# A change to a kernel

A Trainium2 kernel in raw Bass. Each change is traced through the code before it is run; then its result is given, and at the end why.

## The inputs

From the reference program:

~~~python
kernel_name = 'mk_gnn_preln_d4_gnn_r8_81ebe8'
~~~

The reference program's inputs, by name, type and shape:

~~~text
x: float32 [12500, 64]
src: int32 [212500]
dst: int32 [212500]
edge_attr_64: float32 [212500, 64]
edge_weight: float32 [212500]
L0_gnn_weight: float32 [16, 64]
L0_gnn_gamma: float32 [64]
L0_gnn_beta: float32 [64]
L1_gnn_weight: float32 [64, 64]
L1_gnn_bias: float32 [64]
L2_gnn_W1: float32 [64, 64]
L2_gnn_b1: float32 [64]
L2_gnn_W2: float32 [64, 64]
L2_gnn_b2: float32 [64]
L3_gnn_u: float32 [16, 64]
L3_gnn_W1a: float32 [128, 64]
L3_gnn_g1a: float32 [64]
L3_gnn_b1a: float32 [64]
L3_gnn_W1b: float32 [64, 64]
L3_gnn_g1b: float32 [64]
L3_gnn_b1b: float32 [64]
L3_gnn_W2a: float32 [192, 64]
L3_gnn_g2a: float32 [64]
L3_gnn_b2a: float32 [64]
L3_gnn_W2b: float32 [64, 64]
L3_gnn_g2b: float32 [64]
L3_gnn_b2b: float32 [64]
~~~

## The kernel

This version passes the check below. Parts that the changes do not touch are left out, as marked.

~~~python
from contextlib import ExitStack
import concourse.bass as bass
from concourse import mybir
F32 = mybir.dt.float32
BF16 = mybir.dt.bfloat16
I32 = mybir.dt.int32
I16 = mybir.dt.int16
ALU = mybir.AluOpType
ACT = mybir.ActivationFunctionType
AX = mybir.AxisListType.X
ENG = mybir.EngineType
P = 128
N = 12500
E = 212500
D = 64
NB = -(-N // P)
NP = NB * P
LAST = N - (NB - 1) * P
NT = -(-E // P)
VALID = E - (NT - 1) * P
CH = 16
RING = 128
CHUNKS = RING // CH
UNIT = RING
TP = -(-NT // UNIT) * UNIT
ROUNDS = TP // UNIT
PAD = NP
LAG = 96
KS = TP + LAG
assert NT + NB - 1 <= KS
KC = -(-KS // P)
TS = 1760
assert TS >= E // P + 1 + NB and TS % 160 == 0
TRASH = TS * P
TSS = TS + -(-(TP * P - E) // P)
KT = -(-TS // P)
LEAST = -(-E // P)
BODY = 160
BODIES = TS // BODY
CB = 8
DEEP = 5
NOWHERE = NP - 1
LOW = 1e30
TAIL = 32
LOADS = 48
SLACK = 32
EARLY = SLACK - 4
PAIRS_EARLY = 56
BANK_COUNT = 8
BANK = 512
SPARE = NB + 2
# ... lines 52 to 57 stand in the diff
GROUPS = Q // GP
# ... lines 59 to 65 stand in the diff
ROWS = ("l1_bias", "g1a", "b1a", "g1b", "b1b")
class Memory:
    pass
SERIAL = []
def new_semaphore(nc, name):
    SERIAL.append(name)
    return nc.alloc_semaphore(name=f"{name}_{len(SERIAL)}")
def sems(nc, *names):
    return {n: new_semaphore(nc, n) for n in names}
def ring(nc, name, n):
    return [new_semaphore(nc, f"{name}{i}_") for i in range(n)]
def node_rows(ap, lo, hi):
    return ap[lo * P:hi * P, :].rearrange("(b p) f -> p b f", p=P)
def allocate(nc, ctx):
    def sb(name, shape, dt=F32):
        return ctx.enter_context(nc.sbuf_tensor(name, shape, dt))
    def dram(name, shape, dt=F32):
        return nc.dram_tensor(name, shape, dt).ap()
    m = Memory()
# ... lines 85 to 91 stand in the diff
    half = SPARE * D
    m.support = m.both[:, 0:half]
    m.row_ring = arena[:, half:half + RING * D].bitcast(I16)
    m.pair_ring = [arena[:, half + RING * D + i * (CH // 2 * P):half + RING * D + (i + 1) * (CH // 2 * P)] for i in range(2)]
    top = BOTH + EXT
    m.z_ring = arena[:, top:top + RING * D]
    m.out_ring = arena[:, top + RING * D:top + RING * D + 2 * CH * REC]
    at = BANK_COUNT * 3 * RW
    m.part_sums = arena[:, 0:at].rearrange("p (b f) -> p b f", b=BANK_COUNT)
    m.rings = arena[:, at:at + 3 * DEEP * CB * REC]
    at += 3 * DEEP * CB * REC
    m.onehot16 = arena[:, at:at + DEEP * CB * P // 2].bitcast(BF16).rearrange("p (c f s) -> p c f s", c=DEEP, s=CB)
    at += DEEP * CB * P // 2
    m.numbers16 = arena[:, at:at + CB * P // 2].bitcast(BF16).rearrange("p (f s) -> p f s", s=CB)
# ... lines 106 to 113 stand in the diff
    m.fourth_recs = arena[:, at:at + 5 * CB * REC]
    m.fourth_ring = arena[:, at + 5 * CB * REC:at + 5 * CB * REC + 40 * RW]
    assert at + 5 * CB * REC + 40 * RW <= top
    m.onehot8 = m.work[:, 0:4 * CB * P].rearrange("p (c s f) -> p c s f", c=4, s=CB)
    m.together = (m.ext[:, 0:GP * P], m.ext[:, GP * P:2 * GP * P])
    m.turned = (m.ext[:, 2 * GP * P:3 * GP * P], m.ext[:, 3 * GP * P:4 * GP * P])
    m.signs, m.wu = m.ext[:, TP:TP + P], m.ext[0:D, TP + P:TP + 2 * P]
# ... lines 121 to 126 stand in the diff
    m.dst = tables[:, 0, :]
    m.plan = sb("target_plan", [P, KC * P], I32)
    m.sorted_block = m.plan[96:97, :]
    m.sorted_bank = sb("sorted_bank", [P, KC * P], I32)
    m.tiles_upto = sb("tiles_upto", [P, NB], I32)
    m.last_tile = sb("last_tile", [P, NB], I32)
    m.blank_record = sb("blank_record", [P, REC])
    m.sorted_i = sb("sorted_i", [P, 2, KT], I32)
    m.idx = sb("idx", [P, RING], I32)
# ... lines 136 to 138 left out
    m.onehot = sb("onehot", [P, 4, P])
# ... lines 140 to 143 left out
    m.row = {n: sb(f"row_{n}", [P, D]) for n in ROWS}
    m.valid, m.twice, m.u0 = sb("valid", [P, 1]), sb("twice", [P, 1]), sb("u0", [D, 1])
    m.share = sb("share", [P, 1])
    m.zero = sb("zero", [P, P])
# ... lines 148 to 152 left out
    m.block_base = sb("block_base", [P, SPARE])
    m.block_part = sb("block_part", [P, SPARE])
    m.dout = sb("degree_out", [P, NB])
    m.din = sb("degree_in", [P, NB])
# ... lines 157 to 163 left out
    m.banks = ctx.enter_context(nc.psum_tensor("banks", [P, 8 * 512], F32))
    m.psum = [m.banks[:, i * 512:(i + 1) * 512] for i in range(8)]
# ... lines 166 to 172 left out
def constants(nc, m):
    with ExitStack() as ctx:
        s = sems(nc, "iotas", "blank")
        block = ctx.enter_context(nc.Block())
        @block.gpsimd
        def _(pool):
# ... lines 179 to 185 left out
            pool.wait_ge(s["blank"], 4)
            g.affine_select(out=m.ident[:, :], in_=m.ident[:, :], compare_op=ALU.not_equal, fill=1.0,
                            base=0, pattern=[[-1, P]], channel_multiplier=1)
            g.affine_select(out=m.upto[:, :], in_=m.ones[:, :], compare_op=ALU.is_gt, fill=0.0,
                            base=0, pattern=[[1, P]], channel_multiplier=-1)
            for shift in (-D, 0, D):
                part = g.affine_select(out=m.fold[:, :], in_=m.fold[:, :], compare_op=ALU.not_equal, fill=1.0,
                                       base=shift, pattern=[[-1, P]], channel_multiplier=1)
# ... lines 194 to 196 left out
        def _(dve):
            v = nc.vector
            v.memset(m.ident[:, :], 0.0).then_inc(s["blank"], 1)
            v.memset(m.ones[:, :], 1.0).then_inc(s["blank"], 1)
            v.memset(m.fold[:, :], 0.0).then_inc(s["blank"], 1)
            v.memset(m.x[:, NB - 1, :], 0.0).then_inc(s["blank"], 1)
# ... lines 203 to 212 left out
def plan_edges(nc, m, a):
    with ExitStack() as ctx:
        s = sems(nc, "src_in", "dst_in", "ew_in", "flat_in", "ends_in", "x_in", "numbers", "rows16", "rows_out", "index", "target",
                 "index_out", "keys", "tiles", "plan_out", "plan_in", "narrow", "bias", "less", "less_act", "halved", "hist",
                 "summed", "tiles_of", "upto_known", "blank", "lane", "ended", "rows", "filled", "cleared", "loaded", "u_done")
        sb = lambda name, shape, dt=F32: ctx.enter_context(nc.sbuf_tensor(name, shape, dt))
# ... lines 219 to 229 left out
        base = sb("base", [P, BUCKETS])
# ... lines 231 to 258 left out
            sp.wait_ge(s["tiles"], 5)
# ... lines 260 to 300 left out
        def _(dve):
# ... lines 302 to 319 left out
            v.sem_inc(s["index"], 1)
# ... lines 321 to 328 left out
            def rows(done):
                blk, tile, slot = (rows_i[:, r, :] for r in range(3))
# ... lines 331 to 344 left out
            rows("tiles")
# ... lines 346 to 385 left out
            v.tensor_copy(blk, ended[:, :]).then_inc(s["rows"], 1)
            dve.wait_ge(s["rows"], 1)
            v.tensor_scalar(bank, blk, BANK_COUNT - 1, None, ALU.bitwise_and).then_inc(s["rows"], 1)
# ... lines 389 to 399 left out
            nc.tensor.matmul(m.psum[0][:, 0:BUCKETS], m.upto[:, :], hist[:, :], start=True, stop=True).then_inc(s["summed"], 1)
            nc.tensor.matmul(m.psum[1][0:NB, 0:1], hist[:, 0:NB], m.ones[:, 0:1], start=True, stop=True).then_inc(s["summed"], 1)
# ... lines 402 to 404 left out
def layer_norm(nc, m, degrees=None, table=None, copy=None):
    with ExitStack() as ctx:
# ... lines 407 to 409 left out
        to = h if table is None else centred
# ... lines 411 to 466 left out
def group_of(array, group, lo=0, hi=GP, width=D):
    stride = array.shape[2]
# ... lines 469 to 471 left out
def after(u, n=0):
# ... lines 473 to 475 left out
def in_pairs(engine, units, body, lead=None):
# ... lines 477 to 489 left out
    rows = to.rearrange("p (b f) -> p b f", f=D)
# ... lines 491 to 493 left out
def node_product(nc, m, sources, weight, put, rows=None, low_beyond=False):
# ... lines 495 to 588 left out
def settle(engine):
    engine.nop(nofuse=True)
# ... lines 591 to 594 left out
def ahead(k, n):
    return k + 1 + n
def group(nc, engine, plan, row, k, most):
    return run_values(nc, engine, plan[32 * row:32 * row + 1, bass.ds(k, 8)], most)
def scatter_by_source(nc, m, a):
    with ExitStack() as ctx:
        s = sems(nc, "blank", "onehot", "z", "z_added", "cleared", "counted", "placed", "moved", "idx", "scaled", "row", "hid")
        rows_in = ring(nc, "rows_in", CHUNKS)
        attr_in = ring(nc, "attr_in", 2)
# ... lines 604 to 610 left out
        before = LAG - RING
        numbers = m.psum[4][:, 0:BUCKETS]
# ... lines 613 to 619 left out
        def _(sp):
            def rows(i, c):
# ... lines 622 to 624 left out
            def attr(i, c):
                sp.dma_start(m.pair_ring[c % 2], a["attr_pairs"][:, bass.ds(i * (half * P) + c * (CH // 2 * P), CH // 2 * P)]
                             ).then_inc(attr_in[c % 2], 16)
            def both(i, c):
# ... lines 629 to 653 left out
        def _(dve):
# ... lines 655 to 658 left out
            v.tensor_copy(numbers, m.iota_row[:, 0:BUCKETS]).then_inc(s["blank"], 1)
# ... lines 660 to 663 left out
            v.sem_inc(s["idx"], 2)
            v.sem_inc(s["onehot"], EARLY)
            v.sem_inc(s["z_added"], SLACK)
            def beats(i, first, rank):
                blocks, slots = {}, {}
# ... lines 669 to 676 left out
                def count(j):
                    t = i * RING + j
                    dve.wait_ge(s["placed"], t + LAG + EARLY + 1)
                    v.scalar_tensor_tensor(m.counters[:, :], numbers, m.bucket[:, bass.ds(t, 1)],
                                           m.counters[:, :], ALU.is_equal, ALU.add).then_inc(s["counted"], 1)
                def aim(c):
                    h, to = c % 2 * CH, c % 4 * CH
# ... lines 684 to 691 left out
                    v.scalar_tensor_tensor(m.idx[:, to:to + CH], lane, float(TSS), tile, ALU.mult, ALU.add).then_inc(s["idx"], 1)
# ... lines 693 to 703 left out
                def add(j):
# ... lines 705 to 726 left out
        def _(pe):
            pe.sem_inc(s["z"], SLACK)
            def beats(i, first, with_pairs):
                blocks = {}
                for j in range(first, RING):
                    k = i * RING + LAG + j
                    if (LAG + j) % 8 == 0:
                        blocks.update(enumerate(group(nc, ENG.PE, m.plan, 0, k, SPARE - 1), j))
                    if with_pairs and j % 2 == 0:
                        q, n = i * half + j // 2, j // 2
                        c = j // CH
                        if j % CH == 0:
                            pe.wait_ge(attr_in[c % 2], i * (8 * CHUNKS) + c // 2 * 16 + 16)
                        pe.wait_ge(s["row"], q + 1 - since_last(n) + PAIRS_EARLY)
                        nc.tensor.matmul(m.psum[bank_of(n)][:, 0:P], m.pair_ring[c % 2][:, n % 8 * P:(n % 8 + 1) * P],
                                         m.w_pair[:, :], start=True, stop=True).then_inc(s["hid"], 1)
                    pe.wait_ge(s["onehot"], ahead(k, EARLY))
                    pe.wait_ge(s["z_added"], ahead(k - 4, SLACK))
                    nc.tensor.matmul(m.psum[j % 4][:, 0:D], m.onehot[:, j % 4, :], m.support[:, bass.ds(blocks[j] * D, D)],
                                     start=True, stop=True).then_inc(s["z"], 1)
# ... lines 747 to 750 left out
        def _(act):
            a_ = nc.scalar
            act.sem_inc(s["row"], PAIRS_EARLY)
            def pairs(i, first=False):
                for n in range(half):
                    j, q = 2 * n, i * half + n
                    t = i * RING + j
                    slot = j % (2 * CH)
                    z = m.z_ring[:, j * D:(j + 2) * D]
                    act.wait_ge(s["z_added"], t + 1 + NB + SLACK)
                    for e in range(2):
# ... lines 762 to 764 left out
                        done = a_.activation(out[:, slot + e, 0:D], z[:, e * D:(e + 1) * D], ACT.Copy,
# ... lines 766 to 773 left out
            for b in range(NB):
                if b % 8 == 0:
                    last = run_values(nc, ENG.Activation, m.last_tile[0:1, b:min(b + 8, NB)], TS - 1)
# ... lines 777 to 781 left out
        def _(pool):
            pool.wait_ge(s["filled"], 16 * NB)
            with pool.Fori(0, ROUNDS) as i:
                for j in range(RING):
                    slot = j % (2 * CH)
# ... lines 787 to 791 left out
                    nc.gpsimd.indirect_dma_start(m.sorted, bass.IndirectOffsetOnAxis(ap=m.idx[:, j % (4 * CH):j % (4 * CH) + 1], axis=0),
                                                 m.out_ring[:, slot * REC:(slot + 1) * REC], None).then_inc(scattered[slot], 16)
            for done in scattered:
                pool.wait_ge(done, 16 * (TP // (2 * CH)))
def sum_by_source(nc, m, sums):
    with ExitStack() as ctx:
        s = sems(nc, "blank", "lanes", "rest", "lo", "onehot", "room", "summed", "copied", "evacuated", "halfway", "whole", "dst_in")
# ... lines 799 to 801 left out
        width = 3 * RW
# ... lines 803 to 807 left out
        tiles = lambda c: slice(c % DEEP * CB, c % DEEP * CB + CB)
# ... lines 809 to 812 left out
        def _(sp):
            sp.dma_start(m.dst, m.dst_kept).then_inc(s["dst_in"], 16)
            with sp.Fori(0, BODIES) as i:
                for c in range(chunks):
                    n = i * chunks + c
                    sp.wait_ge(s["summed"], n * CB + CB)
                    settle(sp)
                    sp.dma_start(m.rings[:, c % DEEP * CB * REC:(c % DEEP + 1) * CB * REC],
                                 records[:, bass.ds(i * (BODY * REC) + c * (CB * REC), CB * REC)]).then_inc(rec_in[c % DEEP], 16)
                    last = bounded_values(nc, ENG.SP, m.sorted_block[:, bass.ds(n * CB + CB - 1, 1)], NB)[0]
                    sp.wait_ge(s["evacuated"], last + 1)
# ... lines 824 to 826 left out
        def _(dve):
            v = nc.vector
            v.memset(m.banks[:, :], 0.0).then_inc(s["blank"], 1)
            v.tensor_copy(m.numbers16[:, :, :], m.iota_row[:, :].unsqueeze(2).to_broadcast([P, P, CB])).then_inc(s["blank"], 1)
            v.sem_inc(s["rest"], 1)
            dve.wait_ge(s["blank"], 2)
            v.sem_inc(s["evacuated"], BANK_COUNT)
            with dve.Fori(0, BODIES) as i:
                for c in range(chunks):
                    n = i * chunks + c
                    dve.wait_ge(rec_in[c % DEEP], arrived(i, c))
                    dve.wait_ge(s["summed"], n * CB + CB)
                    lanes = m.lanes16[:, c % DEEP, :]
                    v.tensor_copy(lanes.unsqueeze(2), rings[:, 0, tiles(c), REC_LANE:REC_LANE + 1]).then_inc(s["lanes"], 1)
                    v.tensor_tensor(value(c, 1), value(c, 0), part(c, 0), ALU.subtract).then_inc(s["rest"], 1)
                    dve.wait_ge(s["lanes"], n + 1)
                    v.tensor_tensor(m.onehot16[:, c % DEEP, :, :], m.numbers16[:, :, :],
                                    lanes.unsqueeze(1).to_broadcast([P, P, CB]), ALU.is_equal).then_inc(s["onehot"], 1)
# ... lines 845 to 847 left out
        def _(pe):
            pe.sem_inc(s["summed"], early)
            with pe.Fori(0, BODIES) as i:
                for c in range(chunks):
                    n = i * chunks + c
                    banks = run_values(nc, ENG.PE, m.sorted_bank[0:1, bass.ds(n * CB, CB)], (BANK_COUNT - 1) * BANK)
                    pe.wait_ge(s["room"], n * CB + CB)
                    pe.wait_ge(s["onehot"], n + 1)
                    pe.wait_ge(s["lo"], n + 1)
                    settle(pe)
                    for j in range(CB):
                        parts = upper[:, :, c % DEEP * CB + j, 0:RW, 1]
                        to = m.banks[:, bass.ds(banks[j], width)].rearrange("p (n f) -> p n f", n=3)
                        nc.tensor.matmul(to, m.onehot16[:, c % DEEP, :, j], parts,
                                         start=False, stop=False, skip_group_check=True).then_inc(s["summed"], 1)
        @block.scalar
        def _(act):
            a = nc.scalar
            act.sem_inc(s["whole"], BANK_COUNT)
            for b in range(NB):
                if b % 8 == 0:
                    ends = bounded_values(nc, ENG.Activation, m.tiles_upto[0:1, b:min(b + 8, NB)], TS)
                act.wait_ge(s["summed"], ends[b % 8] + early)
                act.wait_ge(s["whole"], b + 1)
                settle(act)
                a.activation(m.part_sums[:, b % BANK_COUNT, :], m.banks[:, bank_of(b)], ACT.Copy).then_inc(s["copied"], 1)
                act.wait_ge(s["copied"], b + 1)
                a.activation(m.banks[:, bank_of(b)], m.zero[:, 0:1].to_broadcast([P, width]), ACT.Copy).then_inc(s["evacuated"], 1)
        @block.gpsimd
        def _(pool):
            g = nc.gpsimd
            for b in range(NB):
                hi, mid, lo = (m.part_sums[:, b % BANK_COUNT, n * RW:(n + 1) * RW] for n in range(3))
                pool.wait_ge(s["copied"], b + 1)
                settle(pool)
                g.tensor_tensor(sums[:, b, :], hi, mid, ALU.add).then_inc(s["halfway"], 1)
                pool.wait_ge(s["halfway"], b + 1)
                g.tensor_tensor(sums[:, b, :], sums[:, b, :], lo, ALU.add).then_inc(s["whole"], 1)
            pool.wait_ge(s["whole"], BANK_COUNT + NB)
# ... lines 887 to 942 stand in the diff
                                targets[:, bass.ds(tiles[j], 1)], ALU.add, ALU.is_equal).then_inc(s["onehot"], 1)
            def add_block(base, j, blocks):
# ... lines 945 to 965 stand in the diff
            def add_bias(block_no):
                part = flat_x[:, bass.ds(block_no * D, SHARE * D)].rearrange("p (b f) -> p b f", f=D)
                v.tensor_tensor(part, part, m.row["l1_bias"][:, :].unsqueeze(1).to_broadcast([P, SHARE, D]), ALU.add)
            if layer == 1:
                add_bias(ROUNDS * SHARE)
# ... lines 971 to 1040 stand in the diff
        def _(pool):
            with pool.Fori(0, ROUNDS) as i:
# ... lines 1043 to 1049 stand in the diff
                    nc.gpsimd.indirect_dma_start(slot(j), None, m.table,
                                                 bass.IndirectOffsetOnAxis(ap=m.idx[:, j:j + 1], axis=0)
                                                 ).then_inc(gathered[j % 32], 16)
def gather_by_source(nc, m):
    with ExitStack() as ctx:
        s = sems(nc, "blank", "taken", "onehot", "summed", "added", "sum", "message", "gram_done", "copied")
        rec_in = ring(nc, "rec_in", 5)
        block = ctx.enter_context(nc.Block())
        GRAM = 4
        lanes, scale = m.psum[7][:, 0:P], m.psum[7][:, P:P + D]
        hid_of = lambda n: m.psum[5 + n % 2][:, :].rearrange("p (s f) -> p s f", f=D)
        SLOTS = 5 * CB
        gathered = ring(nc, "gathered", SLOTS)
# ... lines 1063 to 1066 left out
        slots = m.fourth_ring.rearrange("p (s f) -> p s f", f=RW)
        tiles = lambda c: slice(c % 5 * CB, c % 5 * CB + CB)
        arrived = lambda i, c: i * (chunks // 5 * 16) + c // 5 * 16 + 16
        landed = lambda i, j: i * (BODY // SLOTS * 16) + j // SLOTS * 16 + 16
        @block.sync
        def _(sp):
            with sp.Fori(0, BODIES) as i:
                for c in range(chunks):
                    sp.wait_ge(s["sum"], i * BODY + c * CB + CB)
                    settle(sp)
                    sp.dma_start(m.fourth_recs[:, c % 5 * CB * REC:(c % 5 + 1) * CB * REC],
                                 records[:, bass.ds(i * (BODY * REC) + c * (CB * REC), CB * REC)]).then_inc(rec_in[c % 5], 16)
        @block.vector
        def _(dve):
            v = nc.vector
            v.sem_inc(s["sum"], SLOTS)
            v.sem_inc(s["added"], SLOTS)
            v.memset(m.sums, 0.0).then_inc(s["blank"], 1)
            v.memset(slots[:, :, D:RW], 1.0).then_inc(s["blank"], 1)
# ... lines 1086 to 1088 left out
            def prepare(i, c):
# ... lines 1090 to 1093 left out
                dve.wait_ge(s["summed"], n * CB + (SLOTS - 3 * CB))
                v.tensor_tensor(m.onehot8[:, c % 4, :, :], lanes.unsqueeze(1).to_broadcast([P, CB, P]),
                                rec[:, tiles(c), REC_LANE:REC_LANE + 1].to_broadcast([P, CB, P]),
                                ALU.is_equal).then_inc(s["onehot"], 1)
                dve.wait_ge(s["taken"], n + 1)
            def add_hid(i, j):
                dve.wait_ge(gathered[j % SLOTS], landed(i, j))
                to = slots[:, j % SLOTS, 0:D]
                v.tensor_tensor(to, to, hid_of(j // CB)[:, j % CB, :], ALU.add).then_inc(s["sum"], 1)
            def add_block(i, j, blocks):
                k = i * BODY + j
                dve.wait_ge(s["summed"], ahead(k, SLOTS))
                dve.wait_ge(s["added"], k + SLOTS)
                rows = m.both[:, bass.ds(blocks[j] * RW, RW)]
                v.tensor_tensor(rows[:, 0:D], rows[:, 0:D], m.psum[j % 4][:, 0:D], ALU.add).then_inc(s["added"], 1)
            with dve.Fori(0, BODIES) as i:
                blocks = []
# ... lines 1111 to 1119 left out
        def _(pe):
            pe.sem_inc(s["summed"], SLOTS)
            nc.tensor.matmul(m.psum[GRAM][0:D, 0:RW], m.zero[:, 0:D], m.zero[:, 0:RW], start=True, stop=False, skip_group_check=True)
            pe.wait_ge(s["blank"], 2)
            with pe.Fori(0, BODIES) as i:
                for j in range(BODY):
                    k, c = i * BODY + j, j // CB
                    pe.wait_ge(s["message"], k + 1)
                    row = slots[:, j % SLOTS, :]
                    nc.tensor.matmul(m.psum[GRAM][0:D, 0:RW], row[:, 0:D], row, start=False, stop=False, skip_group_check=True)
                    if j % CB == 0:
                        pe.wait_ge(s["onehot"], i * chunks + c + 1)
                    pe.wait_ge(s["added"], ahead(k - 4, SLOTS))
                    nc.tensor.matmul(m.psum[j % 4][:, 0:D], m.onehot8[:, c % 4, j % CB, :], row[:, 0:D],
                                     start=True, stop=True).then_inc(s["summed"], 1)
            nc.tensor.matmul(m.psum[GRAM][0:D, 0:RW], m.zero[:, 0:D], m.zero[:, 0:RW], start=False, stop=True,
                             skip_group_check=True).then_inc(s["gram_done"], 1)
        @block.scalar
        def _(act):
            with act.Fori(0, BODIES) as i:
                for j in range(BODY):
                    act.wait_ge(s["sum"], ahead(i * BODY + j, SLOTS))
                    row = slots[:, j % SLOTS, 0:D]
# ... lines 1143 to 1156 left out
def bounded_values(nc, engine, ap, most):
    _, values = nc.values_load_multi_w_load_instructions(ap, engines=(engine,), min_val=0, max_val=most)
    return values
def load_parameters(sp, m, a, loaded):
# ... lines 1161 to 1164 left out
    rows = {"l1_bias": a["l1_bias"], "g1a": a["g1a"], "b1a": a["b1a"], "g1b": a["g1b"], "b1b": a["b1b"]}
    n = 0
    def load(to, frm):
        sp.dma_start(to, frm).then_inc(loaded, 16)
        return 1
    column = lambda t: t.rearrange("(p a) -> p a", a=1)
    for name, frm in columns.items():
        n += load(m.col[name][0:D, :], column(frm)) + load(m.col[name][D:P, :], column(frm))
    for name, frm in rows.items():
# ... lines 1174 to 1177 left out
    for name, frm in squares.items():
# ... lines 1179 to 1195 left out
def columns_of(nc, m, terms, to, func=ACT.Copy, bias=None, stats=False):
    T = len(terms)
    assert T <= 2
    units = GROUPS * T
    with ExitStack() as ctx:
# ... lines 1201 to 1215 left out
        def _(pe):
            def turn(i, n):
# ... lines 1218 to 1220 left out
                for b, (lo, hi) in enumerate(BANKS):
                    for q in range(lo, hi):
                        last = nc.tensor.transpose(m.psum[n % 2 * 2 + b][:, (q - lo) * P:(q - lo + 1) * P],
# ... lines 1224 to 1269 left out
def product_of_columns(nc, m, frm, weight, to, bias=None, norm=None, stats=False):
    with ExitStack() as ctx:
# ... lines 1272 to 1274 left out
        def _(pe):
            def body(i, n):
# ... lines 1277 to 1280 left out
                for b, (lo, hi) in enumerate(BANKS):
                    rows = m.together[n][:, lo * P:hi * P] if norm is not None else frm[:, bass.ds(g * (GP * P) + lo * P, (hi - lo) * P)]
# ... lines 1283 to 1311 left out
def add_columns(nc, m, frm, norm=None, out=None):
    with ExitStack() as ctx:
        s = sems(nc, "brought", "turned", "put", "stored")
        block = ctx.enter_context(nc.Block())
        if norm is None:
            @block.gpsimd
            def _(pool):
                def body(i, n):
# ... lines 1320 to 1322 left out
                    nc.gpsimd.tensor_copy(m.together[n], frm[:, bass.ds(g * (GP * P), GP * P)]).then_inc(s["brought"], 1)
# ... lines 1324 to 1346 left out
        def _(pe):
            def body(i, n):
# ... lines 1349 to 1351 left out
                for b, (lo, hi) in enumerate(BANKS):
                    for q in range(lo, hi):
                        last = nc.tensor.transpose(m.psum[n * 2 + b][:, (q - lo) * P:(q - lo + 1) * P],
                                                   m.together[n][:, q * P:(q + 1) * P], m.ident[:, :])
                    last.then_inc(s["turned"], 1)
# ... lines 1357 to 1359 left out
        def _(dve):
            def body(i, n):
                g = 2 * i + n
                for b, (lo, hi) in enumerate(BANKS):
                    dve.wait_ge(s["turned"], after(g, b + 1))
                    x = group_of(m.x, g, lo, hi)
                    nc.vector.tensor_tensor(x, x, m.psum[n * 2 + b][:, 0:(hi - lo) * P].rearrange("p (b f) -> p b f", f=D),
                                            ALU.add).then_inc(s["put"], 1)
            in_pairs(dve, GROUPS, body)
def batch_norm(nc, m, gamma, beta):
    with ExitStack() as ctx:
        s = sems(nc, "step", "folded", "rooted")
# ... lines 1372 to 1376 left out
        def _(dve):
# ... lines 1378 to 1380 left out
            v.tensor_tensor(c[0], mv[:, 0:1], m.share[:, :], ALU.mult).then_inc(s["step"], 1)
            dve.wait_ge(s["folded"], 1)
            v.tensor_copy(c[1], m.psum[0][:, 0:1]).then_inc(s["step"], 1)
            dve.wait_ge(s["step"], 3)
            v.tensor_tensor(c[2], mv[:, 0:1], c[1], ALU.subtract).then_inc(s["step"], 1)
            dve.wait_ge(s["step"], 4)
            v.tensor_tensor(c[2], c[2], c[2], ALU.mult).then_inc(s["step"], 1)
            dve.wait_ge(s["step"], 5)
            v.tensor_tensor(c[2], c[2], mv[:, 1:2], ALU.add).then_inc(s["step"], 1)
            dve.wait_ge(s["step"], 6)
            v.tensor_tensor(c[0], c[2], m.share[:, :], ALU.mult).then_inc(s["step"], 1)
            dve.wait_ge(s["folded"], 2)
            v.tensor_scalar(c[3], m.psum[1][:, 0:1], EPS, None, ALU.add).then_inc(s["step"], 1)
# ... lines 1394 to 1407 left out
        def _(act):
            act.wait_ge(s["step"], 8)
            nc.scalar.activation(c[4], c[3], ACT.Sqrt).then_inc(s["rooted"], 1)
def finish_second_layer(nc, m):
    with ExitStack() as ctx:
        s = sems(nc, "step", "rooted")
        block = ctx.enter_context(nc.Block())
        work = m.work[:, 0:NB * D].rearrange("p (b f) -> p b f", b=NB)
# ... lines 1416 to 1422 stand in the diff
            v.reciprocal(m.stat[:, :], m.stat2[:, :]).then_inc(s["step"], 1)
            dve.wait_ge(s["step"], 3)
            v.tensor_tensor(work, m.pair[:, :, 0:D], m.stat[:, :].unsqueeze(2).to_broadcast([P, NB, D]),
                            ALU.mult).then_inc(s["step"], 1)
            dve.wait_ge(s["step"], 4)
            v.tensor_tensor(m.x[:, :, :], m.x[:, :, :], work, ALU.add)
        @block.scalar
        def _(act):
            act.wait_ge(s["step"], 2)
            nc.scalar.activation(m.stat2[:, :], m.stat[:, :], ACT.Sqrt).then_inc(s["rooted"], 1)
def norm_rows(nc, dve, m, s, first, mean, square, count):
# ... lines 1434 to 1441 left out
    link(v.tensor_scalar(mu, mean, 1.0 / count, None, ALU.mult))
    link(v.tensor_tensor(tmp, mu, mu, ALU.mult))
    link(v.tensor_scalar(var, square, 1.0 / count, None, ALU.mult))
    link(v.tensor_tensor(var, var, tmp, ALU.subtract))
    link(v.tensor_scalar(var, var, 0.0, EPS, ALU.max, ALU.add))
# ... lines 1447 to 1455 left out
def norm_of_edge_input(nc, m):
    with ExitStack() as ctx:
        s = sems(nc, "step", "ready", "brought", "group", "sums", "kept", "turned", "scaled", "formed",
# ... lines 1459 to 1465 left out
        def _(dve):
# ... lines 1467 to 1487 left out
            rows_of_norm(nc, dve, s, m, m.row["g1a"], m.row["b1a"], mu, var, tmp, link)
            v.tensor_tensor(m.w["l3_h"][:, :], m.w["l3_h"][:, :], m.scale_row[:, :], ALU.mult)
        @block.gpsimd
        def _(pool):
            nc.gpsimd.affine_select(out=m.valid[:, :], in_=m.valid[:, :], compare_op=ALU.is_gt, fill=0.0,
                                    base=LAST, pattern=[[0, 1]], channel_multiplier=-1).then_inc(s["ready"], 1)
            pool.wait_ge(s["ready"], 4)
            pool.sem_inc(s["group"], 2)
            def body(i, n):
                g = 2 * i + n
                pool.wait_ge(s["group"], g + 1)
                settle(pool)
                nc.gpsimd.tensor_copy(m.counted[n].rearrange("p (b f) -> p b f", f=RW),
                                      group_of(m.h, g, width=RW)).then_inc(s["brought"], 1)
            in_pairs(pool, GROUPS, body)
        @block.tensor
        def _(pe):
            nc.tensor.matmul(m.psum[0][0:RW, 0:P], m.zero[:, 0:RW], m.ones[:, :], start=True, stop=False,
                             skip_group_check=True)
            pe.wait_ge(s["ready"], 4)
            def body(i, n):
                g = 2 * i + n
# ... lines 1510 to 1516 stand in the diff
            nc.tensor.matmul(m.psum[0][0:RW, 0:P], m.zero[:, 0:RW], m.ones[:, :], start=False, stop=True,
                             skip_group_check=True).then_inc(s["sums"], 1)
            pe.wait_ge(s["kept"], 1)
            nc.tensor.transpose(m.psum[1][:, 0:RW], sums, m.ident[0:RW, 0:RW]).then_inc(s["turned"], 1)
            pe.wait_ge(s["scaled"], 3)
            nc.tensor.matmul(m.psum[2][0:D, 0:D], m.turned_gram[:, 0:D], m.w1a[:, :], start=True, stop=True).then_inc(s["formed"], 1)
            nc.tensor.matmul(m.psum[3][0:D, 0:D], m.gram[:, 0:D], m.w1a_ea[:, :], start=True, stop=True).then_inc(s["formed"], 1)
            nc.tensor.matmul(m.psum[4][:, 0:D], wide_sum, m.w1a[:, :], start=True, stop=True).then_inc(s["products"], 1)
# ... lines 1525 to 1531 left out
def norm_of_edge_output(nc, m):
    with ExitStack() as ctx:
        s = sems(nc, "step", "widened", "formed", "squares", "products", "rooted", "mean")
        block = ctx.enter_context(nc.Block())
        w = m.w["l3_b"]
        wide_sum, prod = m.work[0:D, 0:P], m.work[0:D, P:P + D]
        @block.vector
        def _(dve):
# ... lines 1540 to 1546 left out
            rows_of_norm(nc, dve, s, m, m.row["g1b"], m.row["b1b"], mu, var, tmp, link)
# ... lines 1548 to 1552 left out
            sums = m.both[:, 0:NB * RW].rearrange("p (b f) -> p b f", f=RW)[:, :, 0:D]
# ... lines 1554 to 1566 left out
def gnn_stack(nc, a, out):
    with ExitStack() as ctx:
# ... lines 1569 to 1572 left out
        work = m.work[:, 0:NB * D]
# ... lines 1574 to 1597 left out
        with nc.cleanup_on_exit():
            layer_norm(nc, m)
            norm_of_edge_input(nc, m)
            node_product(nc, m, [m.h], m.w["l3_h"], put_shifted_rows(nc, m, work.rearrange("p (b f) -> p b f", f=D)),
                         rows=work, low_beyond=True)
# ... lines 1603 to 1611 left out
def kernel(**inputs):
# ... lines 1613 to 1627 left out
    attr = np.pad(np.asarray(inputs["edge_attr_64"]), ((0, TP * P - E), (0, 0))).reshape(TP, P, D)
# ... lines 1629 to 1643 left out
    row, col = np.meshgrid(place, place, indexing="ij")
# ... lines 1645 to 1652 left out
~~~

## The check

Each version is built for the chip and then run in the instruction-level simulator with its race detector on. The run must end, and the outputs must be finite and agree with the reference within bounds. A version can fail by a data race, a semaphore race, a deadlock, NaN or inf, wrong values, a read of memory that it has not written, or a refusal by the build. The simulator fills memory that was never written with NaN and refuses most reads of bytes that still belong to an earlier tile. The race detector takes semaphore waits and drains, with what follows from them, as order. Queue order serves between TensorE's matmuls and transposes, except in the row-tile case below; on another engine it does not order a compute instruction's write after an earlier compute instruction's read, whatever the distance. It also counts as data races, when nothing orders them, two engines on one PSUM bank and 32-partition quadrant, reads included; two matmuls from different row tiles of one tiling mode into one bank and quadrant; and two Pool instructions in which different Q7 cores both read or both write the same 16 partitions, the cores being counted from each operand's start partition. A wait on an engine's compute instruction covers its earlier compute instructions. Most reads of SBUF or PSUM bytes last written under another tensor's name are refused, padding included.

## Change 1, to the kernel above

~~~diff
--- before.py
+++ after.py
@@ -52,6 +52,8 @@
 BUCKETS = NB + 1
 RW = D + 1
 REC = 2 * D + 3
+WIDE = 2 * D + 1
+STEP = 2 * RW
 REC_HID, REC_LANE, REC_DST = RW, RW + D, RW + D + 1
 Q = NB // 2
 GP = 7
@@ -59,7 +61,7 @@
 EPS = 1e-5
 ACT_BUCKETS = 60
 BOTH = 2 * SPARE * RW
-EXT = 3644
+EXT = 3772
 NODE = NB * RW
 WEIGHTS = ("hamilton", "l1", "l2a", "l2b", "l3_h", "l3_b", "l3_x", "l3_agg", "l3_out")
 VECTORS = ("gamma", "beta", "l2_b1", "l2_b2", "l3_u", "g2a", "b2a", "g2b", "b2b", "scale", "shift")
@@ -85,7 +87,7 @@
     m.x = sb("x_nodes", [P, NB, D])
     arena = sb("arena", [P, BOTH + EXT + 2 * NODE])
     m.both = arena[:, 0:BOTH]
-    m.pair = m.both[:, 0:NB * 2 * D].rearrange("p (b f) -> p b f", b=NB)
+    m.pair = m.both[:, 0:NB * STEP].rearrange("p (b f) -> p b f", b=NB)
     m.ext = arena[:, BOTH:BOTH + EXT]
     m.h = arena[:, BOTH + EXT:BOTH + EXT + NODE].rearrange("p (b f) -> p b f", b=NB)
     m.work = arena[:, BOTH + EXT + NODE:BOTH + EXT + 2 * NODE]
@@ -106,8 +108,8 @@
     at += CB * P // 2
     m.lanes16 = arena[:, at:at + DEEP * CB // 2].bitcast(BF16).rearrange("p (c s) -> p c s", c=DEEP)
     assert at + DEEP * CB // 2 <= top + NODE
-    m.second_ring = arena[:, BOTH:BOTH + RING * RW]
-    m.gram_ring = [m.work[:, i * CH * D:(i + 1) * CH * D] for i in range(2)]
+    m.second_ring = arena[:, BOTH:BOTH + RING * WIDE]
+    assert RING * WIDE <= EXT + 2 * NODE
     m.third_ring = arena[:, BOTH:BOTH + 2 * RING * D].rearrange("p (a s) -> p a s", a=2)
     m.sums = m.both[:, 0:SPARE * RW]
     at = SPARE * RW
@@ -121,6 +123,7 @@
     m.counted = (m.ext[:, 0:2 * GP * RW], m.ext[:, 2 * GP * RW:4 * GP * RW])
     tables = sb("edge_tables", [P, 4, TP])
     m.ew, m.bucket = tables[:, 0, :], tables[:, 1, :]
+    m.messages = tables[:, 1, 0:8 * D].rearrange("p (s f) -> p s f", f=D)
     pack = tables[:, 2:4, :].rearrange("p a t -> p (a t)")
     m.pack = pack.bitcast(I32).rearrange("p (t a) -> p t a", a=2)
     m.pack_lane = pack.rearrange("p (t a) -> p t a", a=2)[:, :, 0]
@@ -887,56 +890,73 @@
             g.tensor_copy(m.dout[:, :].unsqueeze(2), sums[:, :, D:RW])
 def gather_by_tile(nc, m, a, layer):
     with ExitStack() as ctx:
-        s = sems(nc, "blank", "onehot", "summed", "added", "sum", "message", "landed", "grammed", "gram_done")
+        s = sems(nc, "blank", "onehot", "summed", "added", "sum", "message", "landed", "gram_done")
         gathered = ring(nc, "gathered", 32)
         idx_in = ring(nc, "idx_in", CHUNKS)
-        attr_in = ring(nc, "attr_in", CHUNKS if layer == 2 else 2)
+        attr_in = ring(nc, "attr_in", CHUNKS)
         block = ctx.enter_context(nc.Block())
         GRAM = 4
         SHARE = NB // (ROUNDS + 1)
         assert SHARE * (ROUNDS + 1) == NB
         flat_x = m.x.rearrange("p b f -> p (b f)")
         plan, targets, index = m.plan, m.dst, m.src_index
-        stride = D if layer == 2 else RW
-        slots = {1: m.second_ring, 2: m.third_ring[:, 0, :]}[layer]
-        width = {1: RW, 2: 2 * D}[layer]
+        both_kinds = m.second_ring.rearrange("p (s f) -> p s f", f=WIDE)
+        rows, attrs = m.third_ring[:, 0, :], m.third_ring[:, 1, :]
+        width = {1: WIDE, 2: D}[layer]
         def slot(j):
-            return slots[:, j % RING * stride:j % RING * stride + D]
+            j = j % RING
+            return both_kinds[:, j, 0:D] if layer == 1 else rows[:, j * D:(j + 1) * D]
+        def load(sp, i, c):
+            t = i * RING + c * CH
+            sp.wait_ge(s["summed"], t + CH + NB - RING + SLACK)
+            settle(sp)
+            sp.dma_start(m.idx[:, c * CH:(c + 1) * CH], index[:, bass.ds(t, CH)]).then_inc(idx_in[c], 16)
+            to = both_kinds[:, c * CH:(c + 1) * CH, D:2 * D] if layer == 1 else \
+                attrs[:, c * CH * D:(c + 1) * CH * D].rearrange("p (s f) -> p s f", f=D)
+            frm = a["attr_t"][:, bass.ds(i * (RING * D) + c * (CH * D), CH * D)].rearrange("p (s f) -> p s f", f=D)
+            sp.dma_start(to, frm).then_inc(attr_in[c], 16)
+        def count(engine, i, j):
+            i, j = i + j // RING, j % RING
+            if j % CH == 0:
+                engine.wait_ge(attr_in[j // CH], i * 16 + 16)
+            engine.wait_ge(gathered[j % 32], i * (RING // 32 * 16) + j // 32 * 16 + 16)
+            engine.sem_inc(s["landed"], 1)
         @block.sync
         def _(sp):
-            with sp.Fori(0, ROUNDS) as i:
-                for c in range(CHUNKS):
-                    t = i * RING + c * CH
-                    sp.wait_ge(s["summed"], t + CH + NB - RING + SLACK)
-                    settle(sp)
-                    sp.dma_start(m.idx[:, c * CH:(c + 1) * CH], index[:, bass.ds(t, CH)]).then_inc(idx_in[c], 16)
-                    if layer == 1:
-                        sp.wait_ge(s["grammed"], i * CHUNKS + c + 1)
-                        settle(sp)
-                        sp.dma_start(m.gram_ring[c % 2], a["attr_t"][:, bass.ds(i * (RING * D) + c * (CH * D), CH * D)]
-                                     ).then_inc(attr_in[c % 2], 16)
-                    else:
-                        sp.dma_start(m.third_ring[:, 1, c * CH * D:(c + 1) * CH * D],
-                                     a["attr_t"][:, bass.ds(i * (RING * D) + c * (CH * D), CH * D)]).then_inc(attr_in[c], 16)
+            if layer == 1:
+                with sp.Fori(0, ROUNDS) as i:
+                    for c in range(CHUNKS):
+                        load(sp, i, c)
+            else:
+                def rounds(i, last):
+                    for c in range(CHUNKS):
+                        if c + 1 < CHUNKS:
+                            load(sp, i, c + 1)
+                        elif not last:
+                            load(sp, i + 1, 0)
+                        for j in range(c * CH + 2, min(c * CH + CH + 2, RING) if last else c * CH + CH + 2):
+                            count(sp, i, j)
+                sp.sem_inc(s["landed"], EARLY)
+                load(sp, 0, 0)
+                for j in range(2):
+                    count(sp, 0, j)
+                with sp.Fori(0, ROUNDS - 1) as i:
+                    rounds(i, False)
+                rounds(ROUNDS - 1, True)
         @block.vector
         def _(dve):
             v = nc.vector
+            v.memset(m.both[:, NB * STEP:SPARE * STEP], 0.0).then_inc(s["blank"], 1)
             if layer == 1:
-                v.memset(m.both[:, NB * 2 * D:SPARE * 2 * D], 0.0).then_inc(s["blank"], 1)
-                v.memset(m.pair[:, :, 0:RW], 0.0).then_inc(s["blank"], 1)
-            else:
-                v.memset(m.both[:, NB * 2 * D:SPARE * 2 * D], 0.0).then_inc(s["blank"], 2)
-            if layer == 1:
-                v.memset(slots.rearrange("p (s f) -> p s f", f=RW)[:, :, D:RW], 1.0).then_inc(s["blank"], 1)
-            v.sem_inc(s["sum"], 2 * CH)
+                v.memset(both_kinds[:, :, 2 * D:WIDE], 1.0).then_inc(s["blank"], 1)
+                v.memset(m.pair[:, :, 0:D], 0.0).then_inc(s["blank"], 1)
             v.sem_inc(s["added"], SLACK)
             v.sem_inc(s["onehot"], EARLY)
-            def add_attr(i, j):
-                c = j // CH
-                dve.wait_ge(gathered[j % 32], i * (RING // 32 * 16) + j // 32 * 16 + 16)
-                if j % CH == 0:
-                    dve.wait_ge(attr_in[c], i * 16 + 16)
-                v.tensor_tensor(slot(j), slot(j), m.third_ring[:, 1, j * D:(j + 1) * D], ALU.add).then_inc(s["sum"], 1)
+            def add_attr(base, j, slots):
+                k = base + j
+                dve.wait_ge(s["summed"], ahead(k - 8, SLACK))
+                v.tensor_tensor(m.messages[:, j % 8, :], rows[:, bass.ds(slots[j] * D, D)], attrs[:, bass.ds(slots[j] * D, D)],
+                                ALU.add).then_inc(s["sum"], 1)
             def match(base, j, tiles, blocks):
                 dve.wait_ge(s["summed"], base + j - 3 + SLACK)
                 v.tensor_scalar(m.onehot[:, j % 4, :], m.iota_row[:, :], m.block_base[:, bass.ds(blocks[j], 1)],
@@ -945,21 +965,21 @@
                 k = base + j
                 dve.wait_ge(s["summed"], ahead(k, SLACK))
                 dve.wait_ge(s["added"], k + SLACK)
-                rows = m.both[:, bass.ds(blocks[j] * (2 * D), width)]
+                rows = m.both[:, bass.ds(blocks[j] * STEP, width)]
                 v.tensor_tensor(rows, rows, m.psum[j % 4][:, 0:width], ALU.add).then_inc(s["added"], 1)
-            def beats(base, units, i):
-                tiles, blocks = [], []
+            def beats(base, units):
+                tiles, blocks, slots = [], [], []
                 for j in range(units + 2):
                     if j < units:
                         if j % 8 == 0:
-                            if layer == 1:
-                                last = bounded_values(nc, ENG.DVE, plan[32:33, bass.ds(base + j + 7, 1)], TP - 1)[0]
+                            last = bounded_values(nc, ENG.DVE, plan[32:33, bass.ds(base + j + 7, 1)], TP - 1)[0]
                             blocks += group(nc, ENG.DVE, plan, 0, base + j, SPARE - 1)
                             tiles += group(nc, ENG.DVE, plan, 1, base + j, TP - 1)
-                            if layer == 1:
-                                dve.wait_ge(s["landed"], last + 1 + EARLY)
-                        if i is not None and layer == 2:
-                            add_attr(i, j)
+                            if layer == 2:
+                                slots += group(nc, ENG.DVE, plan, 2, base + j, RING - 1)
+                            dve.wait_ge(s["landed"], last + 1 + EARLY)
+                        if layer == 2:
+                            add_attr(base, j, slots)
                         match(base, j, tiles, blocks)
                     if j >= 2:
                         add_block(base, j - 2, blocks)
@@ -971,70 +991,70 @@
             with dve.Fori(0, ROUNDS) as i:
                 if layer == 1:
                     add_bias(i * SHARE)
-                beats(i * RING, RING, i)
+                beats(i * RING, RING)
             with dve.Fori(0, LAG // TAIL) as i:
-                beats(i * TAIL + TP, TAIL, None)
+                beats(i * TAIL + TP, TAIL)
         @block.tensor
         def _(pe):
-            pe.sem_inc(s["grammed"], 2)
             pe.sem_inc(s["summed"], SLACK)
             if layer == 1:
+                pe.wait_ge(s["blank"], 4)
+            else:
                 nc.tensor.matmul(m.psum[GRAM][0:D, 0:RW], m.zero[:, 0:D], m.zero[:, 0:RW], start=True, stop=False,
                                  skip_group_check=True)
-            pe.wait_ge(s["blank"], 3)
-            def step(base, j, slot_no):
+                pe.wait_ge(s["blank"], 1)
+            def step(base, j, numbers):
                 k = base + j
+                if layer == 1:
+                    if j % 8 == 0:
+                        numbers += group(nc, ENG.PE, plan, 2, k, RING - 1)
+                    frm = m.second_ring[:, bass.ds(numbers[j] * WIDE, WIDE)]
+                else:
+                    pe.wait_ge(s["message"], k + 1)
+                    frm = m.messages[:, j % 8, :]
                 pe.wait_ge(s["onehot"], ahead(k, EARLY))
                 pe.wait_ge(s["added"], ahead(k - 4, SLACK))
-                if layer == 2:
-                    rows = m.third_ring[:, :, bass.ds(slot_no * D, D)]
-                    to = m.psum[j % 4][:, 0:width].rearrange("p (a f) -> p a f", a=2)
-                else:
-                    rows, to = slots[:, bass.ds(slot_no * RW, width)], m.psum[j % 4][:, 0:width]
-                nc.tensor.matmul(to, m.onehot[:, j % 4, :], rows, start=True, stop=True).then_inc(s["summed"], 1)
-            def beats(i):
+                nc.tensor.matmul(m.psum[j % 4][:, 0:width], m.onehot[:, j % 4, :], frm, start=True, stop=True
+                                 ).then_inc(s["summed"], 1)
+            def add_gram(i, j):
+                if j % CH == 0:
+                    pe.wait_ge(attr_in[j // CH], i * 16 + 16)
+                attr = attrs[:, j * D:(j + 1) * D]
+                nc.tensor.matmul(m.psum[GRAM][0:D, 0:D], attr, attr, start=False, stop=False, skip_group_check=True)
+            with pe.Fori(0, ROUNDS) as i:
+                numbers = []
                 for j in range(RING):
-                    c = j // CH
-                    if j % 8 == 0:
-                        numbers = group(nc, ENG.PE, plan, 2, i * RING + j, RING - 1)
-                    if layer == 1:
-                        if j % CH == 0:
-                            pe.wait_ge(attr_in[c % 2], i * (8 * CHUNKS) + c // 2 * 16 + 16)
-                        attr = m.gram_ring[c % 2][:, j % CH * D:(j % CH + 1) * D]
-                        done = nc.tensor.matmul(m.psum[GRAM][0:D, 0:D], attr, attr, start=False, stop=False,
-                                                skip_group_check=True)
-                        if j % CH == CH - 1:
-                            done.then_inc(s["grammed"], 1)
-                    else:
-                        pe.wait_ge(s["message"], ahead(i * RING + j, EARLY))
-                    step(i * RING, j, numbers[j % 8])
-            with pe.Fori(0, ROUNDS) as i:
-                beats(i)
+                    if layer == 2:
+                        add_gram(i, j)
+                    step(i * RING, j, numbers)
             with pe.Fori(0, LAG // TAIL) as i:
+                numbers = []
                 for j in range(TAIL):
-                    if j % 8 == 0:
-                        numbers = group(nc, ENG.PE, plan, 2, i * TAIL + TP + j, RING - 1)
-                    step(i * TAIL + TP, j, numbers[j % 8])
-            if layer == 1:
+                    step(i * TAIL + TP, j, numbers)
+            if layer == 2:
                 nc.tensor.matmul(m.psum[GRAM][0:D, 0:RW], m.zero[:, 0:D], m.zero[:, 0:RW], start=False, stop=True,
                                  skip_group_check=True).then_inc(s["gram_done"], 1)
         @block.scalar
         def _(act):
             a_ = nc.scalar
-            act.sem_inc(s["message"], EARLY)
-            if layer == 2:
-                a_.activation(m.pair[:, :, D:2 * D], m.zero[:, 0:D].unsqueeze(1).to_broadcast([P, NB, D]),
+            if layer == 1:
+                a_.activation(m.pair[:, :, D:WIDE], m.zero[:, 0:RW].unsqueeze(1).to_broadcast([P, NB, RW]),
                               ACT.Copy).then_inc(s["blank"], 1)
-                with act.Fori(0, ROUNDS) as i:
-                    for j in range(RING):
-                        act.wait_ge(s["sum"], i * RING + j + 1 + 2 * CH)
-                        a_.activation(slot(j), slot(j), ACT.Relu).then_inc(s["message"], 1)
-            else:
                 act.sem_inc(s["landed"], EARLY)
                 with act.Fori(0, ROUNDS) as i:
                     for j in range(RING):
-                        act.wait_ge(gathered[j % 32], i * (RING // 32 * 16) + j // 32 * 16 + 16)
-                        act.sem_inc(s["landed"], 1)
+                        count(act, i, j)
+            else:
+                def relu(k, j):
+                    act.wait_ge(s["sum"], k + 1)
+                    row = m.messages[:, j % 8, :]
+                    a_.activation(row, row, ACT.Relu).then_inc(s["message"], 1)
+                with act.Fori(0, ROUNDS) as i:
+                    for j in range(RING):
+                        relu(i * RING + j, j)
+                with act.Fori(0, LAG // TAIL) as i:
+                    for j in range(TAIL):
+                        relu(i * TAIL + TP + j, j)
                 act.wait_ge(s["gram_done"], 1)
                 a_.activation(m.gram[:, 0:D], m.psum[GRAM][0:D, 0:D], ACT.Copy)
         @block.gpsimd
@@ -1043,7 +1063,7 @@
                 for j in range(RING):
                     if j % CH == 0:
                         pool.wait_ge(idx_in[j // CH], i * 16 + 16)
-                    if layer == 1 and j % 8 == 0:
+                    if j % 8 == 0:
                         pool.wait_ge(s["landed"], i * RING + j + 8 - 32 + EARLY)
                     pool.wait_ge(s["summed"], i * RING + j + NB - RING + SLACK)
                     settle(pool)
@@ -1416,7 +1436,7 @@
         @block.vector
         def _(dve):
             v = nc.vector
-            v.tensor_copy(m.din[:, :].unsqueeze(2), m.pair[:, :, D:RW]).then_inc(s["step"], 1)
+            v.tensor_copy(m.din[:, :].unsqueeze(2), m.pair[:, :, 2 * D:WIDE]).then_inc(s["step"], 1)
             dve.wait_ge(s["step"], 1)
             v.tensor_scalar(m.stat[:, :], m.din[:, :], 1.0, None, ALU.max).then_inc(s["step"], 1)
             dve.wait_ge(s["rooted"], 1)
@@ -1510,7 +1530,7 @@
                 pe.wait_ge(s["brought"], g + 1)
                 for b in range(2 * GP):
                     last = nc.tensor.matmul(m.psum[0][0:RW, 0:P], m.counted[n][:, b * RW:(b + 1) * RW],
-                                            m.both[:, bass.ds(g * (2 * GP * 2 * D) + b * 2 * D, 2 * D)],
+                                            m.both[:, bass.ds(g * (2 * GP * STEP) + b * STEP, 2 * D)],
                                             start=False, stop=False, skip_group_check=True)
                 last.then_inc(s["group"], 1)
             in_pairs(pe, GROUPS, body)
~~~

### Trace

1. The hunks, in the diff's order.
 - Constants: `WIDE` = 129, `STEP` = 130, `EXT` 3644 to 3772.
 - `m.pair`: block stride 128 becomes 130.
 - `m.second_ring`: 128 slots of 129; `gram_ring` goes.
 - `m.messages`: 8 x 64 inside `tables[:, 1, :]`, the bytes of `m.bucket`.
 - `gather_by_tile` setup: semaphore `grammed` goes, `attr_in` has 8 entries in both layers, `slot` is rewritten, helpers `load`, `count` appear.
 - SP: layer 1 only loads; layer 2 loads and counts `landed`.
 - DVE: new blanks; `add_attr` writes `m.messages` per step; the group wait on `landed` now holds in both layers.
 - PE: layer 1 multiplies 129 columns; layer 2 multiplies messages and adds the Gram product in bank 4.
 - ACT: layer 1 counts; layer 2 applies Relu per step and copies the Gram.
 - Pool: the `landed` wait now holds in both layers.
 - `finish_second_layer` and `norm_of_edge_input`: column 128 and stride 130.

2. Constants and extents. N = 12500 gives NB = 98 and SPARE = 100. E = 212500 gives NT = 1661, TP = 1664, ROUNDS = 13. BOTH = 13000, and `SPARE * STEP` = 13000; the pair takes 98 x 130 = 12740. The new ring takes 128 x 129 = 16512, and EXT + 2 x 6370 = 16512, so the assertion holds exactly. The arena grows by 128 floats, 512 bytes per partition; the whole total cannot be formed from the printed lines. `m.messages` needs 512 of the row's 1664 floats.

3. Does the wider layer 1 ring read anything unwritten? A slot has three parts: `both_kinds[:, j, 0:D]` from the gather, `D:2 * D` from the attribute DMA, and column 128 from `v.memset(both_kinds[:, :, 2 * D:WIDE], 1.0)`. The accumulators are columns 0:64 by DVE, 64:129 by ACT, and the spare part by DVE. The `blank` increments are three on DVE plus one on ACT, and PE has `pe.wait_ge(s["blank"], 4)`. Every `add_block` follows a `summed` increment behind that wait. Column 129 of a block is unblanked, but the later reads take 0:128 and 128:129 only. The output is 129 fp32, 516 bytes, inside one 2 KiB bank, as the Trainium skill's PSUM page requires. This closes.

4. Does layer 1 progress? SP's load of chunk c in round 0 waits for `summed` at t + 16 + 98 - 128 + 32 = t + 18; with the initial 32, t = 0 passes and t = 16 asks for 34, two real steps. ACT counts independently: after chunk 0 arrives it can count tiles 0 to 15, since Pool's condition at j = 8 is 8 + 8 - 32 + 28 = 12, already below the initial 28. DVE's first group needs `last + 1 + EARLY`, at most 8 counted tiles. It gets 16, runs eight steps, and chunk 1 loads. For k = 8 the last tile is at most 15, still in chunk 0; by then the eight steps have released chunk 1. Layer 1 moves.

5. Are its semaphore rings safe? `gathered[j % 32]` is reused only after Pool's wait at j: landed real j - 24, which covers tiles up to j - 25, the previous users of the eight entries. `attr_in[c]` is raised again only after `summed` is far past the count that waited on it. Nothing remains open there.

6. Layer 2, data. `add_attr` reads row and attribute slots chosen by `plan` row 2 and writes message j % 8 after `ahead(k - 8, SLACK)`, so PE has finished with step k - 8. ACT waits for `sum` at k + 1, PE for `message` at k + 1. The Gram matmul waits for `attr_in`, and bank 4 is opened by a zero matmul with `start=True`. Tile t - 113's last use is at step t - 16 at the latest, and load t waits for t - 14 steps. These orders hold. What seeds `pair[:, :, 0:D]` and preserves its columns 64:128 between the layers is in left-out lines.

7. Layer 2, progress. The counting now sits on SP, between loads. Start of SP: `sem_inc(landed, 28)`, `load(sp, 0, 0)` asks for `summed` >= 0 + 16 + 98 - 128 + 32 = 18 and passes at 32. Then `count` for j = 0 and 1 brings `landed` to 30. In `rounds(0, False)` with c = 0 the next instruction is `load(sp, i, c + 1)`, with t = 16: `summed` >= 16 + 16 + 98 - 128 + 32 = 34. Counting tile 2 comes after it.

8. Who can raise `summed` from 32 to 34? Only PE steps 0 and 1. Step 0 waits for `message` >= 1 and `onehot` >= 29. `message` starts at 0 and needs Relu 0, which needs `sum` >= 1 from `add_attr` 0; `onehot` starts at 28 and needs `match` 0. Both are DVE instructions in `beats`.

9. What does DVE wait for first? At j = 0 it reads `plan[32:33, bass.ds(base + j + 7, 1)]`, the tile of step 7, then runs `dve.wait_ge(s["landed"], last + 1 + EARLY)`, before `add_attr` and `match`. If step 7 handles tile 7, the wait asks for 36 and `landed` stands at 30.

10. Can `last` be 1 or less? The plan's construction is left out. The code's own distances (`t + NB`, `NT + NB - 1 <= KS`, one step per tile and one extra per block change) show that step k handles tile k minus the block changes so far. A last tile of 1 at step 7 would need six block changes within two tiles, 256 edges, while a block has about 212500 / 98 = 2168 edges, some 17 tiles. So `last` is 7, or very near it.

11. Could another agent release it? `landed` in layer 2 is incremented only by SP; ACT's `sem_inc` is in the layer 1 branch. Pool has issued chunk 0's gathers as far as `landed` allows, and their completions raise only `gathered`. No other increment of `summed` exists besides the initial one. The cycle is SP on `summed` 34, PE on `message` and `onehot`, DVE on `landed` 36, SP.

12. The offset of 2 suits a wait per step: the next load needs two steps, and two tiles have been counted. The wait is per eight steps, so six more tiles are wanted than SP will report. The cycle does not depend on DMA timing.

13. Weighing. Layer 1 closes by its `blank`, `landed` and `summed` waits. The left-out lines around `m.work` and the seeds leave a smaller doubt. The stop in layer 2's first group occurs on every schedule, before its first matmul of a message. The forecast is a deadlock.

Verdict before the run: it deadlocks (chance of passing: 6 in 100).

### Result

The version deadlocked.

~~~text
DeadlockException: Deadlock detected!
simulate(): machine quiescent with 6 timeline(s) still parked — deadlock:
  Core 0: DVE waits for SP, SP waits for PE, PE waits for ACT, ACT waits for DVE.
  The program has branches, so an instruction said to be still to come may never run.
  Core 0: DVE is stuck at I-32429 (RegisterAlu, just before kernel.py:958): landed_226 (Sem114) is 30 and must be >= 36. SP I-31660 (EventSemaphore, just after kernel.py:917) would add 1, but comes 6 instructions after I-31642, where SP is stuck; 253 more instructions would add to it.
  Core 0: SP is stuck at I-31642 (EventSemaphore, just before kernel.py:913): summed_222 (Sem110) is 32 and must be >= 34. PE I-40064 (Matmult, kernel.py:1017) would add 1, but comes 2 instructions after I-40061, where PE is stuck; 159 more instructions would add to it.
  Core 0: PE is stuck at I-40061 (RegisterAlu, just before kernel.py:1017): message_225 (Sem113) is 0 and must be >= 1. ACT I-41287 (Activation, kernel.py:1051) would add 1, but ACT is stuck at it; 159 more instructions would add to it.
  Core 0: ACT is stuck at I-41287 (Activation, kernel.py:1051): sum_224 (Sem112) is 0 and must be >= 1. DVE I-32431 (TensorTensor, kernel.py:958) would add 1, but comes 3 instructions after I-32429, where DVE is stuck; 159 more instructions would add to it.
  Core 0: PL is stuck at I-42067 (RegisterAlu, just after kernel.py:1070): idx_in1__261 (Sem149) is 0 and must be >= 16. SP I-31647 (DMACopy, kernel.py:913) would add 16, but comes 2 instructions after I-31642, where SP is stuck; 1 more instruction would add to it.
~~~

## Trying a fix

Steps 7 to 11 found this fault: DVE's `landed` stands at 30 and needs 36, SP's `summed` at 32 and needs 34. A repair must count eight tiles before each later `load`; the SP offset of 2 is the fault, while DVE's group wait serves both layers.

~~~diff
--- before.py
+++ after.py
@@ -935,9 +935,9 @@
                         elif not last:
                             load(sp, i + 1, 0)
-                        for j in range(c * CH + 2, min(c * CH + CH + 2, RING) if last else c * CH + CH + 2):
+                        for j in range(c * CH + 8, min(c * CH + CH + 8, RING) if last else c * CH + CH + 8):
                             count(sp, i, j)
                 sp.sem_inc(s["landed"], EARLY)
                 load(sp, 0, 0)
-                for j in range(2):
+                for j in range(8):
                     count(sp, 0, j)
                 with sp.Fori(0, ROUNDS - 1) as i:
~~~

Load c + 1 needs 16c + 2 real steps. The group at step 16c needs at most 16c + 8 counted tiles, all in loaded chunks, so the cycle opens. Pool needs only j - 30 steps and j - 24 counted tiles. Across a round, counts 128 to 135 follow the next chunk 0 load, and the last round still ends at 1664. The remaining risk is a hidden layer 2 fault or left-out line around `m.messages` or the accumulator columns, judged smaller. Chance of passing: 82 in 100.

The patched version passed the check.

The pass confirms that counting eight tiles first opens the cycle, and the check found no second fault behind it; the patched version was not run on a chip. The patch cures the fault. Each later load now comes after six more counted tiles. "A repair must count eight tiles" holds only with DVE's group wait kept and the counting left on SP: in layer 2, a `landed` wait per step on `tiles[j]` could serve instead, untested. The two changed lines were not run apart.

## Why change 1 failed

The rule comes from the code: a queue that reports tiles and also issues loads has to report, before a load that waits for later steps, every tile that the consumer asks for before those steps. DVE asks per eight steps, but SP reported two tiles.

The original layer 2 had DVE wait per tile on `gathered`, with no group wait on `landed`, and SP only loaded. On a chip the same waits would hang; no race or DMA timing enters.

The trace in hindsight. Steps 7 to 11 decided it, and they hold. Step 10 rested on left-out plan lines and an average of about 2168 edges per block; the message's need of 36 confirms that `last` was 7. Step 11 shortened the cycle's last list by omitting ACT, which step 8 had named. Step 6 left open the seeding of the pair columns between the layers; the deadlock came earlier and does not settle it, while the patched version keeps those lines and passes the check. That pass also bears out step 6's orders, which the first run stopped too early to test.

To carry over. When a count moves onto the queue that also issues the loads, compare how many tiles it reports before its next blocking load with how many the consumer's waits ask for before the steps that this load needs: here 2 against 8.
